# A change to a kernel

A Trainium2 kernel in raw Bass for eight cores. Each change is traced through the code before it is run; then its result is given, and at the end why.

## The inputs

From the reference program:

~~~python
kernel_name = 'mk_rec_standalone_d1_rec_r8_22a765'
~~~

The reference program's inputs, by name, type and shape, before any split over the cores:

~~~text
r_numeric_feats: float32 [1024, 13]
r_user_input: int32 [1024]
r_item_input: int32 [1024]
r_categorical_feats: int32 [1024, 26]
L0_rec_user_emb: float32 [12500, 64]
L0_rec_item_emb: float32 [12500, 64]
L0_rec_cat_tables: float32 [26, 1250, 64]
L0_rec_num_W: float32 [13, 64]
L0_rec_num_b: float32 [13, 64]
L0_rec_Wc: float32 [4, 2624, 2624]
L0_rec_bc: float32 [4, 2624]
L0_rec_W0: float32 [2624, 1024]
L0_rec_b0: float32 [1024]
L0_rec_Wh: float32 [3, 1024, 1024]
L0_rec_bh: float32 [3, 1024]
L0_rec_Wf: float32 [3648, 1]
L0_rec_bf: float32 [1]
~~~

## The kernel

This version passes the check below.

~~~python
import concourse.bass as bass
from concourse import mybir
from contextlib import ExitStack
P = 128
CORES = 8
BATCH = 1024
EMB, N_NUM, N_CAT, VOCAB, N_ROWS = 64, 13, 26, 1250, 12500
D = (2 + N_NUM + N_CAT) * EMB
MLP = 1024
NF = N_CAT + 2
FULL = D // P
HALF = D - FULL * P
HT = MLP // P
NUM0, CAT0 = 2 * EMB, (2 + N_NUM) * EMB
NUM_TILES = (CAT0 - NUM0 + P - 1) // P
L3_COLS = D + 2
SLOT = 2640
RAW, HEADS = 7, 4
BANK = 512
BLOCK = 32
FW_ROWS = P - 2
DENSE_BANK, TURN_BANK = 6, 7
CROSS = [438, 438, 436, 438, 438, 436]
CROSS_L3 = [438, 438, 438, 438, 438, 436]
N_CROSS = 6
XB = 438
LOOKED_UP = [0] + list(range(CAT0, D, P))
X0_GROUPS = [(0, 4), (4, 8), (8, 12), (12, 14)]
X_GROUPS = [(4 * q, 4 * q + 4) for q in range(5)] + [(20, 21)]
H_GROUPS = [(0, 4), (4, 8)]
N_GATHERS = [8, 8, 8, 4]
class Phase:
    def __init__(self, name, weight, source, chunks, bank0, tiles, col0=0, half=None, spans=(), cuts=None, loads=None):
        self.name, self.weight, self.source, self.chunks, self.bank0 = name, weight, source, chunks, bank0
        self.cols, self.col0, self.tiles, self.half = sum(chunks), col0, tiles, half
        self.at = [sum(chunks[:c]) for c in range(len(chunks) + 1)]
        self.n_tiles, self.n_chunks = len(tiles), len(chunks)
        self.spans = [(0, len(chunks))] * (len(tiles) - len(spans)) + list(spans)
        self.first_closing = len(tiles) - max(1, len(spans))
        self.cuts, self.loads = cuts or {}, loads or {}
    def closes(self, t):
        return t >= self.first_closing
    def width(self, t):
        if t == self.half:
            return self.at[self.n_chunks // 2]
        c0, c1 = self.spans[t]
        return self.at[c1] - self.at[c0]
    def pieces(self, t):
        n, w = len(self.tiles[t]), self.width(t)
        if n > 1 and t in self.cuts:
            return [(j * w, (j + 1) * w) for j in range(n)]
        if t in self.cuts:
            ends = [self.at[c] for c in self.cuts[t]]
            return list(zip([0] + ends[:-1], ends))
        return [(0, n * w)]
    def transfers(self, t):
        return self.pieces(t) if t in self.loads else [(0, len(self.tiles[t]) * self.width(t))]
def singles(rows, first=0):
    return [[(row, first + k)] for k, row in enumerate(rows)]
NUM_ROWS = list(range(NUM0, CAT0, P))
ALL_ROWS, H_ROWS = list(range(0, D, P)), list(range(0, MLP, P))
NUM_ORDER = singles(NUM_ROWS[:5]) + [[(NUM_ROWS[6], 6)], [(NUM_ROWS[5], 5)]]
X_ORDER = singles(ALL_ROWS[:19]) + [[(ALL_ROWS[20], 20)], [(ALL_ROWS[19], 19)]]
UP = singles(LOOKED_UP)
UP_FIVES = [[s for (s,) in UP[a:b]] for a, b in ((0, 5), (5, 10), (10, 14))]
H_FOURS = [[s for (s,) in singles(H_ROWS)[a:b]] for a, b in H_GROUPS]
NUM_PAIRS = [[(NUM_ROWS[k], k), (NUM_ROWS[k + 1], k + 1)] for k in (0, 2, 4)]
L3_LAST = [s for (s,) in UP[-3:]]
L3_SPANS = [(0, 2), (2, 4), (4, 5), (5, 6)]
TWOS = [2, 4, 6]
PHASES = [
    Phase("NM", ("w0", 0), "num", [BANK, BANK], DENSE_BANK, NUM_PAIRS[:2] + [[(NUM_ROWS[6], 6)], NUM_PAIRS[2]], half=2),
    Phase("N0", ("wc", 0), "num", CROSS, 0, NUM_ORDER, half=5, cuts={6: TWOS}),
    Phase("L0", ("wc", 0), "x0", CROSS, 0, UP, cuts={13: TWOS}),
    Phase("Ma", ("w0", 0), "x0", [BANK], DENSE_BANK, UP_FIVES),
    Phase("Mb", ("w0", 0), "x0", [BANK], DENSE_BANK, UP_FIVES, col0=BANK),
    Phase("L1", ("wc", 1), "x1", CROSS, 0, X_ORDER, half=19, cuts={20: TWOS}),
    Phase("H0a", ("wh", 0), "h0", [BANK], DENSE_BANK, H_FOURS),
    Phase("H0b", ("wh", 0), "h0", [BANK], DENSE_BANK, H_FOURS, col0=BANK),
    Phase("L2", ("wc", 2), "x2", CROSS, 0, X_ORDER, half=19, cuts={20: TWOS}),
    Phase("H1a", ("wh", 1), "h1", [BANK], DENSE_BANK, H_FOURS),
    Phase("H1b", ("wh", 1), "h1", [BANK], DENSE_BANK, H_FOURS, col0=BANK),
    Phase("N3", ("w3t", 0), "num", CROSS_L3, 0, NUM_ORDER, half=5, cuts={6: TWOS}),
    Phase("H2a", ("wh", 2), "h2", [BANK], DENSE_BANK, H_FOURS),
    Phase("H2b", ("wh", 2), "h2", [BANK], DENSE_BANK, H_FOURS, col0=BANK),
    Phase("L3", ("w3t", 0), "y", CROSS_L3, 0, UP[:-3] + [L3_LAST] * 4, spans=L3_SPANS,
          cuts={10: TWOS, 11: 0, 12: 0, 13: 0, 14: 0}, loads={11, 12, 13, 14})]
PH = {ph.name: ph for ph in PHASES}
INSIDE = {("L1", 7): "Mb", ("L2", 7): "H0b", ("N3", 2): "H1b", ("L3", 3): "H2b"}
ORDER = ["N0", "NM", "L0", "Ma", "L1", "H0a", "L2", "H1a", "N3", "H2a", "L3"]
TILES = []
for _name in ORDER:
    for _t in range(PH[_name].n_tiles):
        if (_name, _t) in INSIDE:
            TILES += [(PH[INSIDE[(_name, _t)]], _k) for _k in range(PH[INSIDE[(_name, _t)]].n_tiles)]
        TILES.append((PH[_name], _t))
PIECES_BEFORE, PE_BEFORE, AT_STREAM = [0], [0], [0]
for _ph, _t in TILES:
    PIECES_BEFORE.append(PIECES_BEFORE[-1] + len(_ph.pieces(_t)))
    PE_BEFORE.append(PE_BEFORE[-1] + (_ph.spans[_t][1] - _ph.spans[_t][0] if _ph.closes(_t) else 1))
    AT_STREAM.append(AT_STREAM[-1] + P * len(_ph.tiles[_t]) * _ph.width(_t))
IN_LOADS = [i for i, (_ph, _t) in enumerate(TILES) if len(_ph.transfers(_t)) > 1]
BIAS_ROW0, _row = {}, 0
for _name, _n in (("M", 8), ("L0", 21), ("L3", 21), ("L1", 21), ("L2", 21), ("H", 24), ("wf", 8)):
    BIAS_ROW0[_name] = _row
    _row += _n
N_BIAS_ROWS = _row
L1_AT, L2_AT, H_AT = 0, 32, 64
N_HB = 8
HB = {"H0a": 0, "H0b": 1, "H1a": 2, "H1b": 3, "H2a": 4, "H2b": 5, "wf": 6}
TURNS = {("N0", 6): [("x0", 0)], ("L0", 2): [("x0", 1)], ("L0", 5): [("x0", 2)], ("L0", 8): [("x0", 3)],
         ("Ma", 2): [("x1", 0)], ("L1", 1): [("x1", 1)], ("L1", 3): [("x1", 2)], ("L1", 5): [("x1", 3)],
         ("Mb", 0): [("x1", 4)], ("L1", 8): [("x1", 5)], ("L1", 10): [("h0", 0)], ("L1", 12): [("h0", 1)],
         ("L2", 0): [("x2", 0)], ("L2", 2): [("x2", 1)], ("L2", 4): [("x2", 2)], ("L2", 6): [("x2", 3)],
         ("H0b", 0): [("x2", 4)], ("L2", 8): [("x2", 5)], ("L2", 11): [("h1", 0)], ("L2", 13): [("h1", 1)],
         ("N3", 3): [("h2", 0)], ("N3", 5): [("h2", 1)]}
PLACES = [(ph.name, t) for ph, t in TILES]
def later(at, n):
    return PLACES[PLACES.index(at) + n]
SPLIT_AFTER = {("N0", 6): 1, ("Ma", 2): 1, ("L1", 1): 1, ("L2", 0): 0, ("L2", 2): 1}
SPLITS = {later(at, SPLIT_AFTER.get(at, 2)): groups for at, groups in TURNS.items()}
SPLITS.update({("L1", 15): [("y", 0)], ("L1", 17): [("y", 1)], ("L1", 19): [("y", 2)], ("L2", 9): [("y", 3)]})
IN_TURN = [g for ph, t in TILES for g in TURNS.get((ph.name, t), [])]
X_OUT = {("Ma", 2): "L0", ("L2", 0): "L1", ("N3", 0): "L2"}
X_DONE = {"L0": 0, "L1": N_CROSS, "L2": 2 * N_CROSS}
RELU_OUT = {("L1", 1): "Ma", ("L1", 8): "Mb", ("L2", 1): "H0a", ("L2", 8): "H0b", ("H1b", 0): "H1a", ("N3", 3): "H1b"}
RELU_NO = {"Ma": 1, "Mb": 2, "H0a": 3, "H0b": 4, "H1a": 5, "H1b": 6}
BANK_AFTER = {"Mb": 1, "H1b": 5, "H2a": 6}
LOGIT_OUT = {("L3", 2): [6], ("L3", 6): [7], ("L3", 14): [0, 1]}
LOGIT_AT_END = [2, 3, 4, 5]
FW_HEADS = {("NM", 1): "N0", ("L0", 1): "NM", ("H2a", 1): "N3"}
FW_RESTS = {("NM", 2): "N0", ("L0", 1): "NM", ("H2a", 1): "N3"}
FW_NO = {"N0": 0, "NM": 6, "N3": 8}
LATE_RESTS, AFTER_LATE_RESTS = ("H2a", 1), ("L3", 0)
NUM_PE, NUM_OUT = ("N0", 1), ("N0", 3)
BIAS_HEADS, BIAS_RESTS, V_SPLIT = ("N0", 0), ("N0", 0), ("N0", 2)
SCALE_F = ("L2", 16)
SPREAD_PE = {("L2", 12): 0, ("L2", 15): 1}
SPREAD_OUT = {("L2", 14): 0, ("L2", 17): 1}
ONES_X = ("N3", 1)
SP_BIAS_OUT, SP_FW_BIAS, SP_ROWS, SP_L3_BIAS = 12, 18, 20, 86
SMALL_AT, _col = {}, 0
for _name, _n in (("idx", NF), ("idx_c", 3 * NF), ("f", NUM_TILES * BLOCK), ("bias", P), ("ident", P), ("v", P),
                  ("marks", N_HB), ("wfc", len(LOOKED_UP)), ("f_wf", NUM_TILES)):
    SMALL_AT[_name] = (_col, _col + _n)
    _col += _n
SMALL_COLS = _col
def groups_of(kind):
    return X0_GROUPS if kind in ("x0", "y") else H_GROUPS if kind[0] == "h" else X_GROUPS
def group_holding(kind, pos):
    return [q for q, (a, b) in enumerate(groups_of(kind)) if a <= pos < b][0]
def chunk_reaching(pos):
    return [c for c in range(N_CROSS) if sum(CROSS[:c + 1]) >= min((pos + 1) * P, D)][0] + 1
def pe_after(i):
    return PE_BEFORE[i + 1]
def chunk_done(name, c):
    for i, (ph, t) in enumerate(TILES):
        if ph.name == name and ph.closes(t) and ph.spans[t][0] <= c < ph.spans[t][1]:
            return PE_BEFORE[i] + c - ph.spans[t][0] + 1
def build(nc, stream, table, small_in, fold, out):
    f32, f32r, i32 = mybir.dt.float32, mybir.dt.float32r, mybir.dt.int32
    ALU, ACT = mybir.AluOpType, mybir.ActivationFunctionType
    bias_dram = nc.dram_tensor("bias_parts", (2, N_BIAS_ROWS * P), f32, kind="Internal").ap()
    n_up = len(LOOKED_UP)
    with ExitStack() as ctx:
        def sb(name, shape, dt=f32):
            return ctx.enter_context(nc.sbuf_tensor(name, shape, dt))
        def sem(name):
            return ctx.enter_context(nc.semaphore(name))
        raw = sb("raw", [P, RAW, SLOT])
        w_lo = nc.alloc_sbuf_tensor_at("w_lo", [P, RAW, SLOT], f32r, offset=nc.sbuf_base - RAW * SLOT * 4)
        w_hi = sb("w_hi", [P, HEADS, SLOT], f32r)
        x0, x = sb("x0", [P, D]), sb("x", [P, D + HALF])
        h = sb("h", [P, MLP])
        st_hi = {"x0": sb("x0T_hi", [P, n_up, P], f32r), "x": sb("xT_hi", [P, FULL + 1, P], f32r),
                 "h": sb("hT_hi", [P, HT, P], f32r)}
        st_lo = {"x0": sb("x0T_lo", [P, n_up, P], f32r), "x": sb("xT_lo", [P, FULL + 1, P], f32r),
                 "h": sb("hT_lo", [P, HT, P], f32r)}
        small = sb("small", [P, SMALL_COLS])
        def part_of(name):
            return small[:, SMALL_AT[name][0]:SMALL_AT[name][1]]
        f_raw = part_of("f").rearrange("p (t c) -> p t c", c=BLOCK)
        f_blocks = sb("f_blocks", [P, NUM_TILES, 4, BLOCK], f32r)
        f_wf, v_raw, v = part_of("f_wf"), part_of("v"), sb("v", [P, P], f32r)
        fw_dense = st_hi["h"][:].rearrange("p t c -> p (t c)")
        fw_cross = st_hi["x"][:].rearrange("p t c -> p (t c)")
        wfh = sb("wfh", [P, MLP])
        y_tmp = wfh[:, 0:BANK]
        wfc, ident = part_of("wfc"), part_of("ident")
        num_fold, feat = h[0:N_NUM + 1, 0:N_NUM * EMB], h[0:N_NUM + 1, N_NUM * EMB:N_NUM * EMB + P]
        bias, bias_hi, bias_lo = part_of("bias"), sb("bias_hi", [P, P], f32r), sb("bias_lo", [P, P], f32r)
        rows = sb("rows", [P, BANK], f32r)
        marks, sel = part_of("marks"), sb("sel", [P, N_HB, P], f32r)
        idx, idx_ok = part_of("idx").bitcast(i32), sb("idx_ok", [P, NF], i32)
        idx_c, idx_f = part_of("idx_c").rearrange("p (k n) -> p k n", k=3), sb("idx_f", [P, 3, NF])
        part, res = sb("part", [P, 8]), sb("res", [1, P])
        one, warm = sb("one", [1, 1]), sb("warm", [1, 1])
        ps = ctx.enter_context(nc.psum_tensor("ps", [P, 8, BANK], f32))
        s_small, s_fold, s_idx_ok = sem("s_small"), sem("s_fold"), sem("s_idx_ok")
        s_f_hi, s_f, s_f_scaled = sem("s_f_hi"), sem("s_f"), sem("s_f_scaled")
        s_v_hi, s_v = sem("s_v_hi"), sem("s_v")
        s_bias_split, s_bias_out = sem("s_bias_split"), sem("s_bias_out")
        s_fw_bias, s_l3_bias, s_rows = sem("s_fw_bias"), sem("s_l3_bias"), sem("s_rows")
        s_sel, s_one = sem("s_sel"), sem("s_one")
        s_spread, s_wfh = sem("s_spread"), sem("s_wfh")
        s_num_mm, s_num = sem("s_num_mm"), sem("s_num")
        s_gather = [sem(f"s_gather{q}") for q in range(len(N_GATHERS))]
        s_raw = [sem(f"s_raw{r}") for r in range(RAW)]
        s_load = {(i, n): sem(f"s_load{i}_{n}") for i in IN_LOADS
                  for n in range(len(TILES[i][0].transfers(TILES[i][1])))}
        s_hi, s_lo, s_pe = sem("s_hi"), sem("s_lo"), sem("s_pe")
        kinds = ("x0", "x1", "h0", "x2", "h1", "h2")
        s_turned = {k: sem(f"s_turned_{k}") for k in kinds}
        s_head = {k: sem(f"s_head_{k}") for k in kinds + ("y",)}
        s_rest = {k: sem(f"s_rest_{k}") for k in kinds + ("y",)}
        s_fw_hi, s_fw = sem("s_fw_hi"), sem("s_fw")
        s_x, s_relu = sem("s_x"), sem("s_relu")
        s_y_sum, s_y = sem("s_y_sum"), sem("s_y")
        s_part, s_logit, s_res, s_stored = sem("s_part"), sem("s_logit"), sem("s_res"), sem("s_stored")
        s_chain = sem("s_chain")
        block = ctx.enter_context(nc.Block())
        def slot(buf, i, a, b, where=slice(0, P)):
            return buf[where, i % buf.shape[1], a:b]
        def loaded(i, piece):
            if i in IN_LOADS:
                return s_load[(i, piece)], 16
            return s_raw[i % RAW], 16 * len([j for j in range(i % RAW, i + 1, RAW) if j not in IN_LOADS])
        def stationary(kind):
            return "x0" if kind in ("x0", "y") else kind[0]
        @block.sync
        def _(sp):
            sp.dma_start(small[:], small_in).then_inc(s_small, 16)
            for i, (ph, t) in enumerate(TILES):
                if i == SP_BIAS_OUT:
                    sp.wait_ge(s_bias_split, 2)
                    for part_no, b in enumerate((bias_hi, bias_lo)):
                        sp.dma_start(bias_dram[part_no].rearrange("(p c) -> p c", c=P),
                                     b[0:N_BIAS_ROWS].bitcast(f32)).then_inc(s_bias_out, 16)
                if i == SP_FW_BIAS:
                    sp.wait_ge(s_bias_out, 32)
                    for name, fw, n in (("M", fw_dense, MLP), ("L0", fw_cross, D)):
                        r0 = BIAS_ROW0[name] * P
                        sp.dma_start(fw[FW_ROWS:P, 0:n].bitcast(f32), bias_dram[:, r0:r0 + n]).then_inc(s_fw_bias, 16)
                if i == SP_ROWS:
                    for name, p0, n, w in (("L1", L1_AT, N_CROSS, XB), ("L2", L2_AT, N_CROSS, XB), ("H", H_AT, N_HB, BANK)):
                        r0 = BIAS_ROW0[name] * P
                        for part_no in range(2):
                            sp.dma_start(rows[p0 + part_no * n:p0 + (part_no + 1) * n, 0:w].bitcast(f32),
                                         bias_dram[part_no, r0:r0 + n * w].rearrange("(c k) -> c k", k=w)
                                         ).then_inc(s_rows, 16)
                if i >= RAW:
                    sp.wait_ge(s_pe, pe_after(i - RAW))
                if i == SP_L3_BIAS:
                    r0 = BIAS_ROW0["L3"] * P
                    sp.dma_start(fw_cross[FW_ROWS:P, 0:L3_COLS].bitcast(f32), bias_dram[:, r0:r0 + L3_COLS]
                                 ).then_inc(s_l3_bias, 16)
                for n, (a, b) in enumerate(ph.transfers(t)):
                    src = stream[AT_STREAM[i] + P * a:AT_STREAM[i] + P * b].rearrange("(p c) -> p c", p=P)
                    sp.dma_start(slot(raw, i, a, b), src).then_inc(loaded(i, n)[0], 16)
            sp.wait_ge(s_res, 1)
            sp.dma_start(out.rearrange("p c -> c p"), res[:]).then_inc(s_stored, 16)
            sp.wait_ge(s_stored, 16)
        @block.gpsimd
        def _(pool):
            pool.wait_ge(s_idx_ok, 1)
            def gather(q, j, at):
                nc.gpsimd.indirect_dma_start(
                    out=x0[:, at:at + EMB], out_offset=None, in_=table,
                    in_offset=bass.IndirectOffsetOnAxis(ap=idx_ok[:, j:j + 1], axis=0)).then_inc(s_gather[q], 16)
            gather(0, N_CAT, 0)
            gather(0, N_CAT + 1, EMB)
            for j in range(N_CAT):
                gather((j + 2) // 8, j, CAT0 + j * EMB)
            pool.wait_ge(s_relu, RELU_NO["Mb"])
            for q, (a, b) in enumerate(X0_GROUPS):
                if q > 0:
                    pool.wait_ge(s_rest["y"], q)
                heads, rests = (s["x0"][:, a:b, :].rearrange("p t c -> p (t c)") for s in (st_hi, st_lo))
                nc.gpsimd.tensor_tensor(y_tmp[:, 0:(b - a) * P], heads, rests, ALU.add).then_inc(s_y_sum, 1)
        def fw_chunk(name, c):
            ph = PH[name]
            return ps[:, ph.bank0 + c, 0:ph.chunks[c]], (fw_dense if name == "NM" else fw_cross)[:, ph.at[c]:ph.at[c + 1]]
        @block.scalar
        def _(act):
            def f_heads():
                for b in (0, 2, 3):
                    ins = nc.scalar.copy(f_blocks[:, :, b, :], f_raw)
                ins.then_inc(s_f_hi, 1)
            def split_heads(kind, q):
                a, b = groups_of(kind)[q]
                if kind == "y":
                    z = y_tmp[:, 0:(b - a) * P]
                    act.wait_ge(s_y_sum, q + 1)
                    for j in range(b - a):
                        tile = z[:, j * P:(j + 1) * P]
                        ins = nc.scalar.activation(tile, tile, ACT.Copy, scale=wfc[:, a + j:a + j + 1])
                    ins.then_inc(s_y, 1)
                    act.wait_ge(s_y, q + 1)
                else:
                    z = ps[:, TURN_BANK, 0:(b - a) * P]
                    act.wait_ge(s_turned[kind], q + 1)
                nc.scalar.copy(st_hi[stationary(kind)][:, a:b, :].rearrange("p t c -> p (t c)"), z).then_inc(s_head[kind], 1)
            act.dma_start(h[0:N_NUM + 1, 0:N_NUM * EMB + P], fold).then_inc(s_fold, 16)
            act.wait_ge(s_one, 1)
            nc.scalar.activation(warm[:], one[:], ACT.Sigmoid)
            act.wait_ge(s_small, 16)
            f_heads()
            for i, (ph, t) in enumerate(TILES):
                at = (ph.name, t)
                if at == BIAS_HEADS:
                    nc.scalar.copy(bias_hi[0:N_BIAS_ROWS], bias[0:N_BIAS_ROWS]).then_inc(s_bias_split, 1)
                if at == V_SPLIT:
                    nc.scalar.copy(v[:], v_raw).then_inc(s_v_hi, 1)
                if at == NUM_OUT:
                    act.wait_ge(s_num_mm, 2)
                    nc.scalar.copy(x0[:, NUM0:NUM0 + 416], ps[:, DENSE_BANK, 0:416]).then_inc(s_num, 1)
                if at in FW_HEADS:
                    for c in range(PH[FW_HEADS[at]].n_chunks):
                        z, kept = fw_chunk(FW_HEADS[at], c)
                        act.wait_ge(s_pe, chunk_done(FW_HEADS[at], c))
                        nc.scalar.copy(kept[0:FW_ROWS], z[0:FW_ROWS]).then_inc(s_fw_hi, 1)
                if at in RELU_OUT:
                    name = RELU_OUT[at]
                    col0 = PH[name].col0
                    act.wait_ge(s_pe, chunk_done(name, 0))
                    nc.scalar.activation(h[:, col0:col0 + BANK], ps[:, DENSE_BANK, :], ACT.Relu).then_inc(s_relu, 1)
                for kind, q in SPLITS.get(at, []):
                    split_heads(kind, q)
                if at == SCALE_F:
                    act.wait_ge(s_f_scaled, 1)
                    f_heads()
                if at in SPREAD_OUT:
                    c = SPREAD_OUT[at]
                    act.wait_ge(s_rest["y"], len(X0_GROUPS))
                    act.wait_ge(s_spread, c + 1)
                    nc.scalar.copy(wfh[:, c * BANK:(c + 1) * BANK], ps[:, DENSE_BANK, :]).then_inc(s_wfh, 1)
                if i >= HEADS:
                    act.wait_ge(s_pe, pe_after(i - HEADS))
                n_loaded = 0
                for n, (a, b) in enumerate(ph.pieces(t)):
                    if n == 0 or i in IN_LOADS:
                        act.wait_ge(*loaded(i, n))
                    nc.scalar.copy(slot(w_hi, i, a, b), slot(raw, i, a, b)).then_inc(s_hi, 1)
            act.wait_ge(s_logit, 1)
            nc.scalar.activation(res[:], ps[0:1, TURN_BANK, 0:P], ACT.Sigmoid).then_inc(s_res, 1)
        @block.vector
        def _(dve):
            n_chain = [0]
            def link(ins):
                n_chain[0] += 1
                ins.then_inc(s_chain, 1)
                dve.wait_ge(s_chain, n_chain[0])
            def f_rests(times):
                dve.wait_ge(s_f_hi, times)
                nc.vector.tensor_tensor(f_blocks[:, :, 1, :], f_raw, f_blocks[:, :, 0, :], ALU.subtract
                                        ).then_inc(s_f, 1)
            def split_rests(kind, q):
                a, b = groups_of(kind)[q]
                z = ps[:, TURN_BANK, 0:(b - a) * P] if kind != "y" else y_tmp[:, 0:(b - a) * P]
                heads, rests = (s[stationary(kind)][:, a:b, :].rearrange("p t c -> p (t c)") for s in (st_hi, st_lo))
                dve.wait_ge(s_head[kind], q + 1)
                nc.vector.tensor_tensor(rests, z, heads, ALU.subtract).then_inc(s_rest[kind], 1)
            def x_read_out(layer, c):
                a, b = PH[layer].at[c], PH[layer].at[c + 1]
                z = ps[:, c, 0:b - a]
                dve.wait_ge(s_pe, chunk_done(layer, c))
                if layer == "L0":
                    dve.wait_ge(s_num, 2)
                if c == N_CROSS - 1 and layer != "L2":
                    nc.vector.scalar_tensor_tensor(x[:, D:D + HALF], z[:, b - a - HALF:], 1.0, x0[:, D - HALF:D],
                                                   ALU.add, ALU.mult)
                nc.vector.scalar_tensor_tensor(x[:, a:b], z, 1.0, x0[:, a:b], ALU.add, ALU.mult).then_inc(s_x, 1)
            def dense_logit(name):
                ph = PH[name]
                w = wfh[:, ph.col0:ph.col0 + BANK]
                k = N_CROSS + ph.col0 // BANK
                dve.wait_ge(s_wfh, 2)
                dve.wait_ge(s_pe, chunk_done(name, 0))
                nc.vector.scalar_tensor_tensor(w, ps[:, DENSE_BANK, :], 0.0, w, ALU.max, ALU.mult,
                                               accum_out=part[:, k:k + 1]).then_inc(s_part, 1)
            def cross_logit(c):
                ph = PH["L3"]
                a, b = ph.at[c], ph.at[c + 1]
                if c == 0:
                    dve.wait_ge(s_x, 3 * N_CROSS)
                dve.wait_ge(s_pe, chunk_done("L3", c))
                nc.vector.scalar_tensor_tensor(x[:, a:b], ps[:, c, 0:b - a], 1.0, x[:, a:b],
                                               ALU.mult, ALU.mult, accum_out=part[:, c:c + 1]).then_inc(s_part, 1)
            nc.vector.memset(one[:], 1.0).then_inc(s_one, 1)
            dve.wait_ge(s_small, 16)
            size, top, base = (idx_c[:, k] for k in range(3))
            n, wrap, at_row = (idx_f[:, k] for k in range(3))
            link(nc.vector.tensor_copy(n, idx))
            link(nc.vector.scalar_tensor_tensor(wrap, n, 0.0, size, ALU.is_lt, ALU.mult))
            link(nc.vector.tensor_tensor(at_row, n, wrap, ALU.add))
            link(nc.vector.scalar_tensor_tensor(n, at_row, 0.0, top, ALU.max, ALU.min))
            nc.vector.tensor_tensor(idx_ok[:], n, base, ALU.add).then_inc(s_idx_ok, 1)
            f_rests(1)
            for i, (ph, t) in enumerate(TILES):
                at = (ph.name, t)
                if at == BIAS_RESTS:
                    dve.wait_ge(s_bias_split, 1)
                    nc.vector.tensor_tensor(bias_lo[0:N_BIAS_ROWS], bias[0:N_BIAS_ROWS], bias_hi[0:N_BIAS_ROWS],
                                            ALU.subtract).then_inc(s_bias_split, 1)
                    nc.vector.tensor_copy(sel[:], marks.unsqueeze(2).to_broadcast([P, N_HB, P])).then_inc(s_sel, 1)
                if at == V_SPLIT:
                    dve.wait_ge(s_v_hi, 1)
                    v_rest = v[3 * BLOCK:FW_ROWS]
                    nc.vector.tensor_tensor(v_rest, v_raw[3 * BLOCK:FW_ROWS], v_rest, ALU.subtract).then_inc(s_v, 1)
                if at == NUM_OUT:
                    dve.wait_ge(s_num_mm, 2)
                    nc.vector.tensor_copy(x0[:, NUM0 + 416:CAT0], ps[:, TURN_BANK, 0:416]).then_inc(s_num, 1)
                if at in FW_RESTS:
                    for c in range(PH[FW_RESTS[at]].n_chunks):
                        z, kept = fw_chunk(FW_RESTS[at], c)
                        block2 = slice(2 * BLOCK, 3 * BLOCK)
                        dve.wait_ge(s_fw_hi, FW_NO[FW_RESTS[at]] + c + 1)
                        nc.vector.tensor_tensor(kept[block2], z[block2], kept[block2], ALU.subtract).then_inc(s_fw, 1)
                if at in X_OUT:
                    for c in range(N_CROSS):
                        x_read_out(X_OUT[at], c)
                for kind, q in SPLITS.get(at, []):
                    split_rests(kind, q)
                if at == SCALE_F:
                    nc.vector.tensor_tensor(f_raw, f_raw, f_wf.unsqueeze(2).to_broadcast(
                        [P, NUM_TILES, BLOCK]), ALU.mult).then_inc(s_f_scaled, 1)
                    f_rests(2)
                if at == ONES_X:
                    nc.vector.memset(x[:, D:L3_COLS], 1.0)
                for c in LOGIT_OUT.get(at, []):
                    if c >= N_CROSS:
                        dense_logit("H2a" if c == N_CROSS else "H2b")
                    else:
                        cross_logit(c)
                for n, (a, b) in enumerate(ph.pieces(t)):
                    dve.wait_ge(s_hi, PIECES_BEFORE[i] + n + 1)
                    nc.vector.tensor_tensor(slot(w_lo, i, a, b), slot(raw, i, a, b), slot(w_hi, i, a, b),
                                            ALU.subtract).then_inc(s_lo, 1)
            for c in LOGIT_AT_END:
                cross_logit(c)
        @block.tensor
        def _(pe):
            def transposes(kind, q):
                a, b = groups_of(kind)[q]
                before = IN_TURN.index((kind, q)) - 1
                if before < 0:
                    pe.wait_ge(s_num, 2)
                    pe.wait_ge(s_small, 16)
                elif (kind, q) == ("x0", 1):
                    pe.wait_ge(s_fw, FW_NO["NM"] + 2)
                else:
                    pe.wait_ge(s_rest[IN_TURN[before][0]], IN_TURN[before][1] + 1)
                if kind == "x0":
                    pe.wait_ge(s_gather[q], 16 * N_GATHERS[q])
                elif kind[0] == "x":
                    pe.wait_ge(s_x, X_DONE["L0" if kind == "x1" else "L1"] + chunk_reaching(b - 1))
                else:
                    pe.wait_ge(s_relu, 2 * int(kind[1]) + q + 1)
                src = {"x0": x0, "x1": x, "x2": x}.get(kind, h)
                for j, pos in enumerate(range(a, b)):
                    col = LOOKED_UP[pos] if kind == "x0" else pos * P
                    mm = nc.tensor.transpose(ps[:, TURN_BANK, j * P:(j + 1) * P], src[:, col:col + P], ident)
                mm.then_inc(s_turned[kind], 1)
            def bias_rows(ph, c, p0, n, mark, start):
                k = slice(p0, p0 + 2 * n)
                w = ph.chunks[c]
                return nc.tensor.matmul(ps[:, ph.bank0 + c, 0:w], sel[k, mark, :], rows[k, 0:w], start=start, stop=False,
                                        skip_group_check=not start)
            def operands(ph):
                if ph.source == "num":
                    return f_blocks[:].rearrange("p t b c -> p t (b c)"), None
                return st_hi[stationary(ph.source)], st_lo[stationary(ph.source)]
            def chunks_of(ph, t):
                if t == ph.half:
                    middle = ph.n_chunks // 2
                    return [c for pair in zip(range(middle), range(middle, ph.n_chunks)) for c in pair]
                return list(range(*ph.spans[t]))
            def slabs_of(ph, t):
                return [(pos, j * ph.width(t) - ph.at[ph.spans[t][0]]) for j, (_, pos) in enumerate(ph.tiles[t])]
            def in_second_half(ph, t, c):
                return t == ph.half and c >= ph.n_chunks // 2
            def product(i, c, st, pos, moving, off, start=False, stop=False):
                ph, t = TILES[i]
                a, n = off + ph.at[c], ph.chunks[c]
                where = slice(0, P)
                if t == ph.half:
                    where = slice(HALF, P) if in_second_half(ph, t, c) else slice(0, HALF)
                    a -= ph.at[ph.n_chunks // 2] if in_second_half(ph, t, c) else 0
                return nc.tensor.matmul(ps[:, ph.bank0 + c, 0:n], st[where, pos, :], moving[where, a:a + n],
                                        start=start, stop=stop, skip_group_check=ph.name in ("L1", "L2"))
            def piece_with(i, c, off):
                ph, t = TILES[i]
                a = off + ph.at[c] - (ph.at[ph.n_chunks // 2] if in_second_half(ph, t, c) else 0)
                return PIECES_BEFORE[i] + 1 + [n for n, (_, b) in enumerate(ph.pieces(t)) if a < b][0]
            def rest_products(i):
                ph, t = TILES[i]
                hi = operands(ph)[0]
                slabs = slabs_of(ph, t)
                for j, (pos, off) in enumerate(slabs):
                    for c in chunks_of(ph, t):
                        pe.wait_ge(s_lo, piece_with(i, c, off))
                        mm = product(i, c, hi, pos, w_lo[:, i % RAW], off, stop=ph.closes(t) and j == len(slabs) - 1)
                mm.then_inc(s_pe, 1)
            for i, (ph, t) in enumerate(TILES):
                at = (ph.name, t)
                if at == NUM_PE:
                    pe.wait_ge(s_fold, 16)
                    for c in range(2):
                        nc.tensor.matmul(ps[:, DENSE_BANK + c, 0:416], feat, num_fold[:, c * 416:(c + 1) * 416],
                                         start=True, stop=True).then_inc(s_num_mm, 1)
                for kind, q in TURNS.get(at, []):
                    transposes(kind, q)
                if at in SPREAD_PE:
                    c = SPREAD_PE[at]
                    pe.wait_ge(s_relu, RELU_NO["H0b"])
                    if c > 0:
                        pe.wait_ge(s_wfh, c)
                    k = slice(H_AT, H_AT + 2 * N_HB)
                    nc.tensor.matmul(ps[:, DENSE_BANK, :], sel[k, HB["wf"] + c, :], rows[k], start=True, stop=True
                                     ).then_inc(s_spread, 1)
                num = ph.source == "num"
                hi, lo = operands(ph)
                heads = w_hi[:, i % HEADS]
                opens = t == 0
                chunks, slabs = chunks_of(ph, t), slabs_of(ph, t)
                first = opens
                if opens and ph.name in ("L1", "L2"):
                    pe.wait_ge(s_sel, 1)
                    pe.wait_ge(s_rows, 96)
                    for c in range(N_CROSS):
                        pe.wait_ge(s_x, X_DONE["L0" if ph.name == "L1" else "L1"] + c + 1)
                        bias_rows(ph, c, L1_AT if ph.name == "L1" else L2_AT, N_CROSS, c, False)
                    first = False
                if opens and ph.source[0] == "h":
                    pe.wait_ge(s_sel, 1)
                    pe.wait_ge(s_rows, 96)
                    if ph.name == "H0a":
                        pe.wait_ge(s_relu, RELU_NO["Mb"])
                    elif ph.name == "H0b":
                        pe.wait_ge(s_relu, RELU_NO["H0a"])
                    elif ph.name == "H1a":
                        pe.wait_ge(s_wfh, 2)
                    elif ph.name == "H2b":
                        pe.wait_ge(s_part, 1)
                    else:
                        pe.wait_ge(s_relu, BANK_AFTER[ph.name])
                    bias_rows(ph, 0, H_AT, N_HB, HB[ph.name], True)
                    first = False
                if opens and ph.name == "NM":
                    pe.wait_ge(s_num, 2)
                    pe.wait_ge(s_rest["x0"], 1)
                if opens and ph.name in ("Ma", "Mb"):
                    pe.wait_ge(s_v, 1)
                    pe.wait_ge(s_fw_bias, 32)
                    if ph.name == "Ma":
                        pe.wait_ge(s_fw, FW_NO["NM"] + 2)
                    if ph.name == "Mb":
                        pe.wait_ge(s_relu, BANK_AFTER["Mb"])
                    nc.tensor.matmul(ps[:, DENSE_BANK, :], v[:], fw_dense[:, ph.col0:ph.col0 + BANK], start=True, stop=False)
                    first = False
                if at == ("L0", ph.n_tiles - 1) or (opens and ph.name == "L3"):
                    pe.wait_ge(s_v, 1)
                    if ph.name == "L0":
                        pe.wait_ge(s_fw_bias, 32)
                    else:
                        pe.wait_ge(s_l3_bias, 16)
                    for c in range(N_CROSS):
                        if ph.name == "L3":
                            pe.wait_ge(s_fw, FW_NO["N3"] + c + 1)
                        nc.tensor.matmul(ps[:, c, 0:ph.chunks[c]], v[:], fw_cross[:, ph.at[c]:ph.at[c + 1]],
                                         start=ph.name == "L3", stop=False)
                    first = False
                if num:
                    pe.wait_ge(s_f, 2 if ph.name == "N3" else 1)
                else:
                    pe.wait_ge(s_rest[ph.source], max(group_holding(ph.source, pos) for pos, _ in slabs) + 1)
                if ph.closes(t) and ph.n_chunks > 1:
                    steps = [(c, j) for c in chunks for j in range(len(slabs))]
                    if ph.spans[t] != (0, ph.n_chunks):
                        steps = [(c, j) for j in range(len(slabs)) for c in chunks]
                    for c, j in steps:
                        pos, off = slabs[j]
                        pe.wait_ge(s_lo, piece_with(i, c, off))
                        product(i, c, hi, pos, heads, off)
                        if lo is not None:
                            product(i, c, lo, pos, heads, off)
                        mm = product(i, c, hi, pos, w_lo[:, i % RAW], off, stop=(j == len(slabs) - 1))
                        if j == len(slabs) - 1:
                            mm.then_inc(s_pe, 1)
                    continue
                for j, (pos, off) in enumerate(slabs):
                    for c in chunks:
                        pe.wait_ge(s_hi, piece_with(i, c, off))
                        if first and j == 0 and ph.name == "L0":
                            pe.wait_ge(s_fw, FW_NO["N0"] + c + 1)
                        if first and j == 0 and ph.name == "N3":
                            pe.wait_ge(s_x, X_DONE["L2"] + c + 1)
                        product(i, c, hi, pos, heads, off, start=(first and j == 0))
                    if lo is not None:
                        for c in chunks:
                            product(i, c, lo, pos, heads, off)
                if at == AFTER_LATE_RESTS:
                    rest_products(i - 1)
                if at != LATE_RESTS:
                    rest_products(i)
            for k in list(range(N_CROSS, 8)) + list(range(N_CROSS)):
                pe.wait_ge(s_part, k - N_CROSS + 1 if k >= N_CROSS else k + 3)
                mm = nc.tensor.matmul(ps[0:1, TURN_BANK, 0:P], part[:, k:k + 1], ident, start=(k == N_CROSS),
                                      stop=(k == N_CROSS - 1))
            mm.then_inc(s_logit, 1)
def kernel(**inputs):
    import numpy as np
    import concourse.bacc as bacc
    from concourse.bass_utils import run_bass_kernel_spmd as run
    v = {k.replace("L0_rec_", "").replace("r_", "", 1) if k.startswith("r_") else k.replace("L0_rec_", ""):
         np.asarray(a) for k, a in inputs.items()}
    f4 = np.float32
    wf = v["Wf"][:, 0]
    w3t = np.zeros((1, D, L3_COLS), f4)
    w3t[0, :, :D] = v["Wc"][3].T
    w3t[0, :, D] = v["bc"][3]
    weights = {"wc": v["Wc"], "w0": v["W0"][None], "wh": v["Wh"], "w3t": w3t}
    blocks = []
    for ph, t in TILES:
        w = weights[ph.weight[0]][ph.weight[1]]
        c0, c1 = ph.spans[t]
        if t == ph.half:
            row = ph.tiles[t][0][0]
            split = ph.at[ph.n_chunks // 2]
            tile = np.zeros((P, split), f4)
            tile[:HALF] = w[row:row + HALF, ph.col0:ph.col0 + split]
            tile[HALF:, :ph.cols - split] = w[row:row + HALF, ph.col0 + split:ph.col0 + ph.cols]
        else:
            tile = np.concatenate([w[row:row + P, ph.col0 + ph.at[c0]:ph.col0 + ph.at[c1]] for row, _ in ph.tiles[t]],
                                  axis=1)
        blocks += [tile[:, a:b].reshape(-1) for a, b in ph.transfers(t)]
    stream = np.concatenate(blocks)
    bias = np.zeros((N_BIAS_ROWS, P), f4)
    def place(name, b, shift=0):
        at = BIAS_ROW0[name] * P + shift
        bias.reshape(-1)[at:at + b.size] = b
    place("M", v["b0"])
    place("L0", v["bc"][0])
    place("L3", np.concatenate([wf[:D], v["bf"]]))
    at = PH["L1"].at
    for name, k in (("L1", 1), ("L2", 2)):
        for c in range(N_CROSS):
            place(name, v["bc"][k][at[c]:at[c + 1]], c * XB)
    place("H", v["bh"].reshape(-1))
    place("wf", wf[D:])
    marks = np.zeros((P, N_HB), f4)
    for p0, n in ((L1_AT, N_CROSS), (L2_AT, N_CROSS), (H_AT, N_HB)):
        for k in range(2 * n):
            marks[p0 + k, k % n] = 1
    fold = np.zeros((N_NUM + 1, N_NUM * EMB), f4)
    for j in range(N_NUM):
        fold[j, j * EMB:(j + 1) * EMB] = v["num_W"][j]
    fold[N_NUM] = v["num_b"].reshape(-1)
    feats = np.concatenate([v["numeric_feats"].T, np.ones((1, BATCH), f4)])
    v_in = np.zeros((4, BLOCK, BATCH), f4)
    v_in[:, :N_NUM + 1] = feats
    v_in = v_in.reshape(P, BATCH)
    v_in[FW_ROWS:] = 1
    n_rows = N_NUM * EMB
    f_in, f_scale = np.zeros((NUM_TILES * P, BLOCK), f4), np.ones(NUM_TILES * P, f4)
    for j in range(N_NUM):
        f_in[j * EMB:(j + 1) * EMB, j] = v["num_W"][j]
    f_in[:n_rows, N_NUM] = v["num_b"].reshape(-1)
    f_scale[:n_rows] = wf[NUM0:CAT0]
    f_in[n_rows:], f_scale[n_rows:] = f_in[n_rows - HALF:n_rows], f_scale[n_rows - HALF:n_rows]
    f_in = f_in.reshape(NUM_TILES, P, BLOCK).transpose(1, 0, 2).reshape(P, NUM_TILES * BLOCK)
    f_scale = f_scale.reshape(NUM_TILES, P).T
    idx = np.concatenate([v["categorical_feats"], v["user_input"][:, None], v["item_input"][:, None]], axis=1)
    size = np.array([VOCAB] * N_CAT + [N_ROWS] * 2, f4)
    base = np.array([VOCAB * j for j in range(N_CAT)] + [N_CAT * VOCAB, N_CAT * VOCAB + N_ROWS], f4)
    idx_cst = np.ascontiguousarray(np.broadcast_to(np.stack([size, size - 1, base]), (P, 3, NF)))
    table = np.concatenate([v["cat_tables"].reshape(-1, EMB), v["user_emb"], v["item_emb"]])
    wf_col = np.stack([wf[r:r + P] for r in LOOKED_UP], axis=1)
    bias_cols = np.zeros((P, P), f4)
    bias_cols[:N_BIAS_ROWS] = bias
    fixed = {"idx_c": idx_cst.reshape(P, 3 * NF), "f": f_in, "bias": bias_cols, "ident": np.eye(P, dtype=f4),
             "marks": marks, "wfc": wf_col, "f_wf": f_scale}
    maps = []
    for core in range(CORES):
        mine = slice(core * P, (core + 1) * P)
        small = np.zeros((P, SMALL_COLS), f4)
        own = {"idx": np.ascontiguousarray(idx[mine].astype(np.int32)).view(f4), "v": v_in[:, mine]}
        for name, a in {**fixed, **own}.items():
            small[:, SMALL_AT[name][0]:SMALL_AT[name][1]] = a
        maps.append({"stream": stream, "table": np.ascontiguousarray(table), "small_in": small,
                     "fold": np.concatenate([fold, feats[:, mine]], axis=1)})
    nc = bacc.Bacc("TRN2", target_bir_lowering=False, num_devices=CORES)
    aps = [nc.dram_tensor(k, a.shape, mybir.dt.from_np(a.dtype), kind="ExternalInput").ap()
           for k, a in maps[0].items()]
    o = nc.dram_tensor("prob", (P, 1), mybir.dt.float32, kind="ExternalOutput").ap()
    build(nc, *aps, o)
    r = run(nc, maps, core_ids=list(range(CORES)))
    return np.concatenate([r.results[core]["prob"] for core in range(CORES)], axis=0)
~~~

## The check

Each version is built for the chip and then run in the instruction-level simulator with its race detector on. The run must end, and the outputs must be finite and agree with the reference within bounds. A version can fail by a data race, a semaphore race, a deadlock, NaN or inf, wrong values, a read of memory that it has not written, or a refusal by the build. The simulator fills memory that was never written with NaN and refuses most reads of bytes that still belong to an earlier tile. The race detector takes semaphore waits and drains, with what follows from them, as order. Queue order serves between TensorE's matmuls and transposes, except in the row-tile case below; on another engine it does not order a compute instruction's write after an earlier compute instruction's read, whatever the distance. It also counts as data races, when nothing orders them, two engines on one PSUM bank and 32-partition quadrant, reads included; two matmuls from different row tiles of one tiling mode into one bank and quadrant; and two Pool instructions in which different Q7 cores both read or both write the same 16 partitions, the cores being counted from each operand's start partition. A wait on an engine's compute instruction covers its earlier compute instructions. Most reads of SBUF or PSUM bytes last written under another tensor's name are refused, padding included.

## Change 1, to the kernel above

~~~diff
--- before.py
+++ after.py
@@ -15,7 +15,8 @@
 NUM_TILES = (CAT0 - NUM0 + P - 1) // P
 L3_COLS = D + 2
 SLOT = 2640
-RAW, HEADS = 7, 4
+HEADS, ROW, RING = 4, 2048, 9 * 2048
+N_SEMS = 16
 BANK = 512
 BLOCK = 32
 FW_ROWS = P - 2
@@ -53,8 +54,6 @@
             ends = [self.at[c] for c in self.cuts[t]]
             return list(zip([0] + ends[:-1], ends))
         return [(0, n * w)]
-    def transfers(self, t):
-        return self.pieces(t) if t in self.loads else [(0, len(self.tiles[t]) * self.width(t))]
 def singles(rows, first=0):
     return [[(row, first + k)] for k, row in enumerate(rows)]
 NUM_ROWS = list(range(NUM0, CAT0, P))
@@ -94,12 +93,40 @@
         if (_name, _t) in INSIDE:
             TILES += [(PH[INSIDE[(_name, _t)]], _k) for _k in range(PH[INSIDE[(_name, _t)]].n_tiles)]
         TILES.append((PH[_name], _t))
-PIECES_BEFORE, PE_BEFORE, AT_STREAM = [0], [0], [0]
+PIECES_BEFORE, PE_BEFORE, START, ROUNDS = [0], [0], [], [[]]
+_at = 0
 for _ph, _t in TILES:
     PIECES_BEFORE.append(PIECES_BEFORE[-1] + len(_ph.pieces(_t)))
     PE_BEFORE.append(PE_BEFORE[-1] + (_ph.spans[_t][1] - _ph.spans[_t][0] if _ph.closes(_t) else 1))
-    AT_STREAM.append(AT_STREAM[-1] + P * len(_ph.tiles[_t]) * _ph.width(_t))
-IN_LOADS = [i for i, (_ph, _t) in enumerate(TILES) if len(_ph.transfers(_t)) > 1]
+    _size = len(_ph.tiles[_t]) * _ph.width(_t)
+    if _at + _size > RING:
+        _at = 0
+        ROUNDS.append([])
+    START.append(_at)
+    ROUNDS[-1].append(len(START) - 1)
+    _at += _size
+def end_of(i):
+    ph, t = TILES[i]
+    return START[i] + len(ph.tiles[t]) * ph.width(t)
+TRANSFERS = []
+for _r, _tiles in enumerate(ROUNDS):
+    _cuts = {end_of(_tiles[-1])}
+    _free = [i for i in _tiles if not TILES[i][0].loads or TILES[i][1] not in TILES[i][0].loads]
+    _cuts |= set(range(0, end_of(_free[-1]) if _free else 0, ROW))
+    for i in _tiles:
+        if i not in _free:
+            _cuts |= {START[i]} | {START[i] + b for _, b in TILES[i][0].pieces(TILES[i][1])}
+    _ends = sorted(_cuts | {0})
+    TRANSFERS += [(_r, a, b) for a, b in zip(_ends, _ends[1:])]
+def covering(i, a, b):
+    r = [r for r, tiles in enumerate(ROUNDS) if i in tiles][0]
+    return [k for k, (q, c, d) in enumerate(TRANSFERS) if q == r and c < START[i] + b and d > START[i] + a]
+def overwritten(k):
+    r, c, d = TRANSFERS[k]
+    return max((i for tiles in ROUNDS[:r] for i in tiles if START[i] < d and end_of(i) > c), default=None)
+def begins_with(k):
+    r, c, d = TRANSFERS[k]
+    return [i for i in ROUNDS[r] if c <= START[i] < d]
 BIAS_ROW0, _row = {}, 0
 for _name, _n in (("M", 8), ("L0", 21), ("L3", 21), ("L1", 21), ("L2", 21), ("H", 24), ("wf", 8)):
     BIAS_ROW0[_name] = _row
@@ -167,8 +194,8 @@
             return ctx.enter_context(nc.sbuf_tensor(name, shape, dt))
         def sem(name):
             return ctx.enter_context(nc.semaphore(name))
-        raw = sb("raw", [P, RAW, SLOT])
-        w_lo = nc.alloc_sbuf_tensor_at("w_lo", [P, RAW, SLOT], f32r, offset=nc.sbuf_base - RAW * SLOT * 4)
+        raw = sb("raw", [P, RING])
+        w_lo = nc.alloc_sbuf_tensor_at("w_lo", [P, RING], f32r, offset=nc.sbuf_base - RING * 4)
         w_hi = sb("w_hi", [P, HEADS, SLOT], f32r)
         x0, x = sb("x0", [P, D]), sb("x", [P, D + HALF])
         h = sb("h", [P, MLP])
@@ -205,9 +232,7 @@
         s_spread, s_wfh = sem("s_spread"), sem("s_wfh")
         s_num_mm, s_num = sem("s_num_mm"), sem("s_num")
         s_gather = [sem(f"s_gather{q}") for q in range(len(N_GATHERS))]
-        s_raw = [sem(f"s_raw{r}") for r in range(RAW)]
-        s_load = {(i, n): sem(f"s_load{i}_{n}") for i in IN_LOADS
-                  for n in range(len(TILES[i][0].transfers(TILES[i][1])))}
+        s_raw = [sem(f"s_raw{r}") for r in range(N_SEMS)]
         s_hi, s_lo, s_pe = sem("s_hi"), sem("s_lo"), sem("s_pe")
         kinds = ("x0", "x1", "h0", "x2", "h1", "h2")
         s_turned = {k: sem(f"s_turned_{k}") for k in kinds}
@@ -219,44 +244,44 @@
         s_part, s_logit, s_res, s_stored = sem("s_part"), sem("s_logit"), sem("s_res"), sem("s_stored")
         s_chain = sem("s_chain")
         block = ctx.enter_context(nc.Block())
-        def slot(buf, i, a, b, where=slice(0, P)):
-            return buf[where, i % buf.shape[1], a:b]
-        def loaded(i, piece):
-            if i in IN_LOADS:
-                return s_load[(i, piece)], 16
-            return s_raw[i % RAW], 16 * len([j for j in range(i % RAW, i + 1, RAW) if j not in IN_LOADS])
+        def in_ring(buf, i, a, b):
+            return buf[:, START[i] + a:START[i] + b]
+        def landed(k):
+            return s_raw[k % N_SEMS], 16 * (k // N_SEMS + 1)
         def stationary(kind):
             return "x0" if kind in ("x0", "y") else kind[0]
         @block.sync
         def _(sp):
             sp.dma_start(small[:], small_in).then_inc(s_small, 16)
-            for i, (ph, t) in enumerate(TILES):
-                if i == SP_BIAS_OUT:
+            at_stream = 0
+            for k, (_, c0, c1) in enumerate(TRANSFERS):
+                now = begins_with(k)
+                if SP_BIAS_OUT in now:
                     sp.wait_ge(s_bias_split, 2)
                     for part_no, b in enumerate((bias_hi, bias_lo)):
                         sp.dma_start(bias_dram[part_no].rearrange("(p c) -> p c", c=P),
                                      b[0:N_BIAS_ROWS].bitcast(f32)).then_inc(s_bias_out, 16)
-                if i == SP_FW_BIAS:
+                if SP_FW_BIAS in now:
                     sp.wait_ge(s_bias_out, 32)
                     for name, fw, n in (("M", fw_dense, MLP), ("L0", fw_cross, D)):
                         r0 = BIAS_ROW0[name] * P
                         sp.dma_start(fw[FW_ROWS:P, 0:n].bitcast(f32), bias_dram[:, r0:r0 + n]).then_inc(s_fw_bias, 16)
-                if i == SP_ROWS:
+                if SP_ROWS in now:
                     for name, p0, n, w in (("L1", L1_AT, N_CROSS, XB), ("L2", L2_AT, N_CROSS, XB), ("H", H_AT, N_HB, BANK)):
                         r0 = BIAS_ROW0[name] * P
                         for part_no in range(2):
                             sp.dma_start(rows[p0 + part_no * n:p0 + (part_no + 1) * n, 0:w].bitcast(f32),
                                          bias_dram[part_no, r0:r0 + n * w].rearrange("(c k) -> c k", k=w)
                                          ).then_inc(s_rows, 16)
-                if i >= RAW:
-                    sp.wait_ge(s_pe, pe_after(i - RAW))
-                if i == SP_L3_BIAS:
+                if overwritten(k) is not None:
+                    sp.wait_ge(s_pe, pe_after(overwritten(k)))
+                if SP_L3_BIAS in now:
                     r0 = BIAS_ROW0["L3"] * P
                     sp.dma_start(fw_cross[FW_ROWS:P, 0:L3_COLS].bitcast(f32), bias_dram[:, r0:r0 + L3_COLS]
                                  ).then_inc(s_l3_bias, 16)
-                for n, (a, b) in enumerate(ph.transfers(t)):
-                    src = stream[AT_STREAM[i] + P * a:AT_STREAM[i] + P * b].rearrange("(p c) -> p c", p=P)
-                    sp.dma_start(slot(raw, i, a, b), src).then_inc(loaded(i, n)[0], 16)
+                src = stream[at_stream:at_stream + P * (c1 - c0)].rearrange("(p c) -> p c", p=P)
+                sp.dma_start(raw[:, c0:c1], src).then_inc(landed(k)[0], 16)
+                at_stream += P * (c1 - c0)
             sp.wait_ge(s_res, 1)
             sp.dma_start(out.rearrange("p c -> c p"), res[:]).then_inc(s_stored, 16)
             sp.wait_ge(s_stored, 16)
@@ -336,11 +361,13 @@
                     nc.scalar.copy(wfh[:, c * BANK:(c + 1) * BANK], ps[:, DENSE_BANK, :]).then_inc(s_wfh, 1)
                 if i >= HEADS:
                     act.wait_ge(s_pe, pe_after(i - HEADS))
-                n_loaded = 0
+                waited = -1
                 for n, (a, b) in enumerate(ph.pieces(t)):
-                    if n == 0 or i in IN_LOADS:
-                        act.wait_ge(*loaded(i, n))
-                    nc.scalar.copy(slot(w_hi, i, a, b), slot(raw, i, a, b)).then_inc(s_hi, 1)
+                    for k in covering(i, a, b):
+                        if k > waited:
+                            act.wait_ge(*landed(k))
+                            waited = k
+                    nc.scalar.copy(w_hi[:, i % HEADS, a:b], in_ring(raw, i, a, b)).then_inc(s_hi, 1)
             act.wait_ge(s_logit, 1)
             nc.scalar.activation(res[:], ps[0:1, TURN_BANK, 0:P], ACT.Sigmoid).then_inc(s_res, 1)
         @block.vector
@@ -434,7 +461,7 @@
                         cross_logit(c)
                 for n, (a, b) in enumerate(ph.pieces(t)):
                     dve.wait_ge(s_hi, PIECES_BEFORE[i] + n + 1)
-                    nc.vector.tensor_tensor(slot(w_lo, i, a, b), slot(raw, i, a, b), slot(w_hi, i, a, b),
+                    nc.vector.tensor_tensor(in_ring(w_lo, i, a, b), in_ring(raw, i, a, b), w_hi[:, i % HEADS, a:b],
                                             ALU.subtract).then_inc(s_lo, 1)
             for c in LOGIT_AT_END:
                 cross_logit(c)
@@ -499,7 +526,7 @@
                 for j, (pos, off) in enumerate(slabs):
                     for c in chunks_of(ph, t):
                         pe.wait_ge(s_lo, piece_with(i, c, off))
-                        mm = product(i, c, hi, pos, w_lo[:, i % RAW], off, stop=ph.closes(t) and j == len(slabs) - 1)
+                        mm = product(i, c, hi, pos, in_ring(w_lo, i, 0, end_of(i) - START[i]), off, stop=ph.closes(t) and j == len(slabs) - 1)
                 mm.then_inc(s_pe, 1)
             for i, (ph, t) in enumerate(TILES):
                 at = (ph.name, t)
@@ -584,7 +611,7 @@
                         product(i, c, hi, pos, heads, off)
                         if lo is not None:
                             product(i, c, lo, pos, heads, off)
-                        mm = product(i, c, hi, pos, w_lo[:, i % RAW], off, stop=(j == len(slabs) - 1))
+                        mm = product(i, c, hi, pos, in_ring(w_lo, i, 0, end_of(i) - START[i]), off, stop=(j == len(slabs) - 1))
                         if j == len(slabs) - 1:
                             mm.then_inc(s_pe, 1)
                     continue
@@ -620,7 +647,7 @@
     w3t[0, :, :D] = v["Wc"][3].T
     w3t[0, :, D] = v["bc"][3]
     weights = {"wc": v["Wc"], "w0": v["W0"][None], "wh": v["Wh"], "w3t": w3t}
-    blocks = []
+    laid = []
     for ph, t in TILES:
         w = weights[ph.weight[0]][ph.weight[1]]
         c0, c1 = ph.spans[t]
@@ -633,8 +660,9 @@
         else:
             tile = np.concatenate([w[row:row + P, ph.col0 + ph.at[c0]:ph.col0 + ph.at[c1]] for row, _ in ph.tiles[t]],
                                   axis=1)
-        blocks += [tile[:, a:b].reshape(-1) for a, b in ph.transfers(t)]
-    stream = np.concatenate(blocks)
+        laid.append(tile)
+    rounds = [np.concatenate([laid[i] for i in tiles], axis=1) for tiles in ROUNDS]
+    stream = np.concatenate([rounds[r][:, c0:c1].reshape(-1) for r, c0, c1 in TRANSFERS])
     bias = np.zeros((N_BIAS_ROWS, P), f4)
     def place(name, b, shift=0):
         at = BIAS_ROW0[name] * P + shift
~~~

### Trace

1. Hunks in order.
   - Constants: `RAW` and its seven slots go; `ROW = 2048`, `RING = 18432` and `N_SEMS = 16` arrive.
   - `transfers` is removed. `START`, `ROUNDS`, `TRANSFERS`, `covering`, `overwritten` and `begins_with` are new.
   - `raw` and `w_lo` become `[P, RING]`, aliased at `nc.sbuf_base - RING * 4`.
   - `s_raw` becomes 16 semaphores; the twelve `s_load` are removed.
   - The SP loop runs over transfers, not tiles.
   - ACT waits on `landed(k)` for each covering transfer. DVE and PE address `w_lo` through `in_ring`.
   - The host lays `stream` out by round and transfer.

2. Space and alias. `raw` held 7*2640*4 = 73920 bytes per partition and now holds 73728. `w_lo` starts 73728 bytes below `sbuf_base` directly after `raw` is allocated, so both names start together. The widest tile is 3*876 = 2628, below `SLOT` 2640, so `w_hi` still fits. Semaphores fall from 19 to 16.

3. Tile indices: N0 0-6, NM 7-10, L0 11-24, Ma 25-27, L1 with Mb 28-51, H0a 52-53, L2 with H0b 54-76, H1a 77-78, N3 with H1b 79-87, H2a 88-89, L3 with H2b 90-106.

   Packing into 18432, with round ends:
   - R0 tiles 0-6, 17056; R1 7-14, 17152; R2 15-21, 18368; R3 22-28, 17664.
   - R4 29-35, 18304; R5 36-42, 17728; R6 43-49, 18368; R7 50-56, 15904.
   - R8 57-63, 17216; R9 64-70, 18368; R10 71-77, 16480; R11 78-84, 16648.
   - R12 85-91, 15914; R13 92-98, 17226; R14 99-106, 18382.

4. Transfers per round. An end above 16384 gives 9; R7 and R12 give 8. R0 to R13 total 14*9 - 2 = 124. In R14 the last free tile is 102, ending at 10504: starts 0, 2048, ..., 10240 give six transfers. Tiles 103 to 106 have three pieces each, adding twelve. R14 therefore has 18 transfers, k = 124 to 141.

5. Host layout. `rounds[r][:, c0:c1].reshape(-1)` in `TRANSFERS` order matches SP's running `at_stream`, which advances by P*(c1-c0). Each round's cuts run from 0 to `end_of(_tiles[-1])`, so every tile column is loaded. The half tiles are 1312 wide (1314 in N3), and their second halves need 1312. The values agree.

6. Are raw bytes overwritten too early? `overwritten(k)` takes the largest tile of any earlier round that overlaps, and SP waits for `pe_after` of it. PE's increments run in tile order, including the deferred rests of tile 89, and PE on a tile follows ACT's read and DVE's `w_lo` write of it. First trip: k = 9 (R1, columns 0-2048) waits for tile 0. Middle: R8's first waits for tile 50. A short previous round falls back to an older tile, which really is the last user. All byte reuse is ordered.

7. Deadlock? A transfer waits only on earlier-round tiles, and a tile needs only its own round's transfers. Tile 12 starts at 9280 in R1, 18 at 7872 and 20 at 13120 in R2; their bias DMAs wait on early splits and come well before PE needs `s_fw_bias` or `s_rows`. No cycle.

8. `SP_L3_BIAS` = 86 starts at 2626 in R12, within transfer 2048-4096. R11's tile 79 occupies 2048-4674, so `pe_after(79)` precedes the `fw_cross` write, exactly the old 86-7. L2, the last reader of `st_hi["x"]`, ended at tile 76. This write is safe.

9. Does ACT wait for all the data? `covering(i, a, b)` names every overlapping transfer of the round; `waited` skips only transfers already waited on in this tile. Each value is 16*(k//16+1), the full count provided transfers on one semaphore are serial.

10. That proviso needs `k+16` to be issued only after every ACT wait for `k`. Ordinary case: local 7 of a round follows a nine-transfer round and shares with that round's local 0. Its region 14336-16384 waits for a tile there, later than the tiles using local 0. R8 local 8 shares with R7 local 0; its own `overwritten` is tile 49, but SP already waited for tile 56 at local 7. These close by SP program order.

11. R14's early tail: k = 133 (13132-14008) waits for tile 97 and shares with k = 117 (4096-6144), which covers tiles 93 and 94. k = 134 to 139 wait for tile 98 and share with 118 to 123, whose last user is tile 98. These close too.

12. k = 140 shares `s_raw[12]` with k = 124, both in R14. k = 140 writes 17510-17946. R13 ends at 17226, R12, R11 and R10 end lower, so `overwritten(140)` is tile 70 of R9. SP's strongest earlier wait is `pe_after(98)`, from k = 139 (17074-17510). k = 124 loads 0-2048, used first by tile 99. Does anything through tile 98 show k = 124 landed? ACT's `act.wait_ge(*landed(124))` stands in tile 99, after all of 98's copies; PE's completion of 98 needs 98's `s_hi` and `s_lo`, and nothing from tile 99. No other wait joins SP to tile 99.

13. Hence `s_raw[12] >= 128` for k = 124 is concurrent with the 16 increments of k = 140. The semaphore stands at 112 after k = 108, so either DMA's increments, or a mixture, can reach 128. The Trainium skill's DMA page states that completion is not FIFO per issuing engine and that two DMAs in flight on one semaphore can satisfy the earlier wait early. Both being on SP's queue gives no order.

14. k = 141 (17946-18382) repeats this with k = 125 (2048-4096, tiles 99 and 100) on `s_raw[13]`: its `overwritten` is tile 70 again. The removed `s_load` semaphores had kept the fine transfers of the last tiles off shared counters.

15. Operands: `in_ring(w_lo, ...)` is a two-dimensional f32r slice, indexed afterwards by partition and column as before; starts are 4-byte aligned. Nothing there is refused.

16. Weighing: bytes, layout and progress close. The fault is that 18 transfers of the final round run over 16 semaphores, and the last two have no wait covering their predecessors. An early pass could also let ACT read unlanded raw data, but the unordered increment against ACT's wait exists on every schedule and is the first thing the detector should report. A semaphore race is forecast.

Verdict before the run: it fails with a semaphore race (chance of passing: 8 in 100).

### Result

The version failed with a semaphore race.

~~~text
SemaphoreRace: SP (I-339) increments semaphore 135:s_raw12 from 128 to 144 and is not ordered after Activation (I-985)'s wait for it >= 128, which can be met by SP (I-307) (incremented it to 128) and also by this update: on hardware the wait may pass after either.
~~~

## Trying a fix

Steps 12 and 13 found it: `s_raw12` reaches 128 with k = 124 (I-307), and k = 140 (I-339) takes it to 144, unordered against Activation's wait (I-985). Step 14's k = 141 is mended too: 18 semaphores give R14's transfers one each.

~~~diff
--- before.py
+++ after.py
@@ -17,5 +17,5 @@
 SLOT = 2640
 HEADS, ROW, RING = 4, 2048, 9 * 2048
-N_SEMS = 16
+N_SEMS = 18
 BANK = 512
 BLOCK = 32
~~~

Now k = 140 and 141 follow 122 and 123, whose tiles end at 98, already waited for. Elsewhere the predecessor lies in an earlier round than the one whose tiles SP has waited for, or its last user is covered, also past the eight-transfer R7 and R12. `landed` adjusts its counts itself. The ring semaphores number 18, below the original 19. The main risk is a separate fault in the ring that the first report hid. Chance of passing: 90 in 100.

The patched version passed the check.

The run confirms that 18 semaphores close the reported race and that no second fault shows in the simulator (the patched version was not run on a chip). The patch cures the fault and adds no wait, so the ring and its overlap stay. It spends two more semaphores. `N_SEMS = 18` is the smallest value that works: with 17, k = 141 would share with k = 124. No other place needs mending.

## Why change 1 failed

The deciding rule is that of the Trainium skill's DMA page: two DMAs in flight on one semaphore can meet the earlier wait early. ACT could then copy stale `raw`, so a chip can be harmed (not run).

The old kernel was protected because SP waited for `pe_after(i - RAW)`, the previous tile on the same `s_raw`, and the four last tiles had their own `s_load`.

The trace in hindsight. The cause was reached, and steps 12 and 13 decided it.

Step 5 is false: "The half tiles are 1312 wide (1314 in N3), and their second halves need 1312" omits NM, whose half tile is 512 wide with a 512 second half.

Step 6 is false: "R8's first waits for tile 50". Columns 0-2048 meet tile 50 (0-1312) and tile 51 (1312-3936), and the maximum is 51. Step 10 opens too strictly: "That proviso needs `k+16` to be issued only after every ACT wait for `k`". An increment that a wait did not count is also safe when it is ordered after the increments that the wait counted, so SP could instead wait for `k` itself to land. SP has neither order for k = 140. None of the three changes the finding.

Step 14's `s_raw[13]` pair was never reported by a run; the patched version lacks it. That version also settles the doubts on packing, stream layout and the aliased ring, in the simulator only.

To carry over. When DMA completion semaphores are dealt out round-robin in place of one per slot, check for each k that the issuer has waited on something that follows either the consumer's wait for transfer k minus the semaphore count or the full completion of that transfer. Count the finely cut last round, where a wait for reuse of bytes can point far back.
